# Last group of the row norm before the sixteen-hop stage: its scaling moves from the scalar engine to the vector engine, with a shorter warm-up

A Trainium2 kernel in raw Bass, reviewed for correctness before it was run.

## The reference

~~~python
import numpy as np
import jax
import jax.numpy as jnp
def _softmax(x, axis=-1):
    return jax.nn.softmax(x, axis=axis)
def _gelu(x):
    return jax.nn.gelu(x, approximate=True)
def _silu(x):
    return jax.nn.silu(x)
def _sigmoid(x):
    return jax.nn.sigmoid(x)
def _layernorm(x, axis=-1, eps=1e-05):
    m = jnp.mean(x, axis=axis, keepdims=True)
    v = jnp.var(x, axis=axis, keepdims=True)
    return (x - m) / jnp.sqrt(v + eps)
def _scatter_add(tgt, idx, src, axis=0):
    return tgt.at[idx].add(src)
def _segment_sum(src, seg, n):
    return jax.ops.segment_sum(src, seg, n)
kernel_name = 'mk_gnn_resnorm_d4_gnn_r16_1fafc5'
def setup_inputs(seed: int=0):
    np.random.seed(seed)
    _w = jnp.asarray
    def _rec_inputs():
        import jax
        import jax.numpy as jnp
        _gk = jax.random.key(seed)
        x = -0.0001006 + 1 * jax.random.normal(jax.random.fold_in(_gk, 1), (3125, 96), jnp.float32)
        _s = jax.random.randint(jax.random.fold_in(_gk, 2), (25000,), 0, 3125, jnp.int32)
        _d = jax.random.randint(jax.random.fold_in(_gk, 3), (25000,), 0, 3125, jnp.int32)
        _loop = jnp.arange(3125, dtype=jnp.int32)
        src = jnp.concatenate([_s, _d, _loop])
        dst = jnp.concatenate([_d, _s, _loop])
        _o = jnp.argsort(dst, stable=True)
        src = src[_o]
        dst = dst[_o]
        edge_attr_32 = 0.000196303 + 1.00016 * jax.random.normal(jax.random.fold_in(_gk, 11), (53125, 32), jnp.float32)
        return (x, src, dst, edge_attr_32)
    x, src, dst, edge_attr_32 = _rec_inputs()
    def _L0_gnn_setup():
        import jax, jax.numpy as jnp
        import numpy as np
        N_NODES = 3125
        N_FEAT = 96
        N_EDGES = 50000
        K_HOPS = 2
        key = jax.random.key(seed)
        k1, k2 = jax.random.split(key)
        x = jax.random.normal(k1, (N_NODES, N_FEAT), dtype=jnp.float32)
        edge_index = jax.random.randint(k2, (2, N_EDGES), 0, N_NODES, dtype=jnp.int64)
        return {'x': x, 'edge_index': edge_index}
    _L0_gnn_all = _L0_gnn_setup()
    _L0_gnn_in = {k: v for k, v in _L0_gnn_all.items() if k in ()}
    del _L0_gnn_all
    def _L1_gnn_setup():
        import jax, jax.numpy as jnp
        import numpy as np
        N, E = (3125, 50000)
        DIN = DOUT = 96
        DE = 32
        def _egnn_conv(x, src, dst, edge_attr, W_msg, W_edge, W_root, b):
            msg = x[src] @ W_msg + edge_attr @ W_edge
            agg = jax.ops.segment_max(msg, dst, num_segments=x.shape[0])
            agg = jnp.where(jnp.isneginf(agg), 0.0, agg)
            return agg + x @ W_root + b
        key = jax.random.key(seed)
        ks = jax.random.split(key, 10)
        rn = lambda k, sh, sc: jax.random.normal(k, sh, jnp.float32) * sc
        return {'X': rn(ks[0], (N, DIN), 1.0), 'edge_index': jax.random.randint(ks[1], (2, E), 0, N, jnp.int32), 'edge_attr': rn(ks[2], (E, DE), 1.0), 'W1_msg': rn(ks[3], (DIN, DOUT), DIN ** (-0.5)), 'W1_edge': rn(ks[4], (DE, DOUT), DE ** (-0.5)), 'W1_root': rn(ks[5], (DIN, DOUT), DIN ** (-0.5)), 'b1': jnp.zeros((DOUT,), jnp.float32), 'W2_msg': rn(ks[6], (DOUT, DOUT), DOUT ** (-0.5)), 'W2_edge': rn(ks[7], (DE, DOUT), DE ** (-0.5)), 'W2_root': rn(ks[8], (DOUT, DOUT), DOUT ** (-0.5)), 'b2': jnp.zeros((DOUT,), jnp.float32)}
    _L1_gnn_all = _L1_gnn_setup()
    _L1_gnn_in = {k: v for k, v in _L1_gnn_all.items() if k in ('W1_msg', 'W1_edge', 'W1_root', 'b1', 'W2_msg', 'W2_edge', 'W2_root', 'b2')}
    del _L1_gnn_all
    def _L2_gnn_setup():
        import jax, jax.numpy as jnp
        import numpy as np
        K = 16
        ALPHA = 0.1
        key = jax.random.key(seed)
        k1, k2 = jax.random.split(key)
        N, E, D = (3125, 50000, 96)
        x = jax.random.normal(k1, (N, D), dtype=jnp.float32)
        edge_index = jax.random.randint(k2, (2, E), 0, N, dtype=jnp.int64)
        return {'x': x, 'edge_index': edge_index}
    _L2_gnn_all = _L2_gnn_setup()
    _L2_gnn_in = {k: v for k, v in _L2_gnn_all.items() if k in ()}
    del _L2_gnn_all
    def _L3_gnn_setup():
        import jax, jax.numpy as jnp
        import numpy as np
        from jax.ops import segment_sum
        N_NODES = 3125
        N_EDGES = 50000
        D_IN = 96
        D_OUT = 96
        EPS = 1e-05
        def _gcn_conv(x, row, col, n, W, b):
            ones = jnp.ones(row.shape[0], dtype=x.dtype)
            deg = segment_sum(ones, col, num_segments=n)
            dinv = jnp.where(deg > 0, jax.lax.rsqrt(deg), 0.0)
            norm = dinv[row] * dinv[col]
            xw = x @ W
            msg = xw[row] * norm[:, None]
            return segment_sum(msg, col, num_segments=n) + b
        key = jax.random.key(seed)
        ks = jax.random.split(key, 9)
        return {'x': jax.random.normal(ks[0], (N_NODES, D_IN), dtype=jnp.float32), 'edge_index': jax.random.randint(ks[1], (2, N_EDGES), 0, N_NODES, dtype=jnp.int64), 'W1': jax.random.normal(ks[2], (D_IN, D_IN), dtype=jnp.float32) / np.sqrt(D_IN), 'b1': jax.random.normal(ks[3], (D_IN,), dtype=jnp.float32) * 0.1, 'gn_weight': 1.0 + 0.1 * jax.random.normal(ks[4], (D_IN,), dtype=jnp.float32), 'gn_bias': 0.1 * jax.random.normal(ks[5], (D_IN,), dtype=jnp.float32), 'gn_mean_scale': 1.0 + 0.1 * jax.random.normal(ks[6], (D_IN,), dtype=jnp.float32), 'W2': jax.random.normal(ks[7], (D_IN, D_OUT), dtype=jnp.float32) / np.sqrt(D_IN), 'b2': jax.random.normal(ks[8], (D_OUT,), dtype=jnp.float32) * 0.1}
    _L3_gnn_all = _L3_gnn_setup()
    _L3_gnn_in = {k: v for k, v in _L3_gnn_all.items() if k in ('W1', 'b1', 'gn_weight', 'gn_bias', 'gn_mean_scale', 'W2', 'b2')}
    del _L3_gnn_all
    return {'x': x, 'src': src, 'dst': dst, 'edge_attr_32': edge_attr_32, 'L1_gnn_W1_msg': _L1_gnn_in['W1_msg'], 'L1_gnn_W1_edge': _L1_gnn_in['W1_edge'], 'L1_gnn_W1_root': _L1_gnn_in['W1_root'], 'L1_gnn_b1': _L1_gnn_in['b1'], 'L1_gnn_W2_msg': _L1_gnn_in['W2_msg'], 'L1_gnn_W2_edge': _L1_gnn_in['W2_edge'], 'L1_gnn_W2_root': _L1_gnn_in['W2_root'], 'L1_gnn_b2': _L1_gnn_in['b2'], 'L3_gnn_W1': _L3_gnn_in['W1'], 'L3_gnn_b1': _L3_gnn_in['b1'], 'L3_gnn_gn_weight': _L3_gnn_in['gn_weight'], 'L3_gnn_gn_bias': _L3_gnn_in['gn_bias'], 'L3_gnn_gn_mean_scale': _L3_gnn_in['gn_mean_scale'], 'L3_gnn_W2': _L3_gnn_in['W2'], 'L3_gnn_b2': _L3_gnn_in['b2']}
def reference(x, src, dst, edge_attr_32, L1_gnn_W1_msg, L1_gnn_W1_edge, L1_gnn_W1_root, L1_gnn_b1, L1_gnn_W2_msg, L1_gnn_W2_edge, L1_gnn_W2_root, L1_gnn_b2, L3_gnn_W1, L3_gnn_b1, L3_gnn_gn_weight, L3_gnn_gn_bias, L3_gnn_gn_mean_scale, L3_gnn_W2, L3_gnn_b2):
    import jax
    import jax.numpy as jnp
    def _L0_gnn_ref(x, edge_index):
        import jax, jax.numpy as jnp
        import numpy as np
        N_NODES = 3125
        N_FEAT = 96
        N_EDGES = 50000
        K_HOPS = 2
        N = x.shape[0]
        loops = jnp.arange(N, dtype=edge_index.dtype)
        src = jnp.concatenate([edge_index[0], loops])
        dst = jnp.concatenate([edge_index[1], loops])
        ew = jnp.ones(src.shape[0], dtype=x.dtype)
        deg = jax.ops.segment_sum(ew, dst, num_segments=N)
        deg_inv_sqrt = jnp.where(deg > 0, jax.lax.rsqrt(deg), jnp.zeros_like(deg))
        norm = deg_inv_sqrt[src] * ew * deg_inv_sqrt[dst]
        def hop(h):
            return jax.ops.segment_sum(norm[:, None] * h[src], dst, num_segments=N)
        h = x
        for _ in range(K_HOPS):
            h = hop(h)
        return h
    def _L1_gnn_ref(X, edge_index, edge_attr, W1_msg, W1_edge, W1_root, b1, W2_msg, W2_edge, W2_root, b2):
        import jax, jax.numpy as jnp
        import numpy as np
        N, E = (3125, 50000)
        DIN = DOUT = 96
        DE = 32
        def _egnn_conv(x, src, dst, edge_attr, W_msg, W_edge, W_root, b):
            msg = x[src] @ W_msg + edge_attr @ W_edge
            agg = jax.ops.segment_max(msg, dst, num_segments=x.shape[0])
            agg = jnp.where(jnp.isneginf(agg), 0.0, agg)
            return agg + x @ W_root + b
        src, dst = (edge_index[0], edge_index[1])
        c1 = jax.nn.leaky_relu(_egnn_conv(X, src, dst, edge_attr, W1_msg, W1_edge, W1_root, b1))
        c2 = jax.nn.leaky_relu(_egnn_conv(c1, src, dst, edge_attr, W2_msg, W2_edge, W2_root, b2))
        return c2
    def _L2_gnn_ref(x, edge_index):
        import jax, jax.numpy as jnp
        import numpy as np
        K = 16
        ALPHA = 0.1
        N = x.shape[0]
        loop = jnp.arange(N, dtype=edge_index.dtype)
        row = jnp.concatenate([edge_index[0], loop])
        col = jnp.concatenate([edge_index[1], loop])
        deg = jax.ops.segment_sum(jnp.ones_like(col, dtype=x.dtype), col, num_segments=N)
        deg_inv_sqrt = jnp.where(deg > 0, jax.lax.rsqrt(jnp.maximum(deg, 1e-30)), 0.0)
        norm = (deg_inv_sqrt[row] * deg_inv_sqrt[col])[:, None]
        h = x
        for _ in range(K):
            h_neighbors = jax.ops.segment_sum(norm * h[row], col, num_segments=N)
            h = (1.0 - ALPHA) * h_neighbors + ALPHA * x
        return h
    def _L3_gnn_ref(x, edge_index, W1, b1, gn_weight, gn_bias, gn_mean_scale, W2, b2):
        import jax, jax.numpy as jnp
        import numpy as np
        from jax.ops import segment_sum
        N_NODES = 3125
        N_EDGES = 50000
        D_IN = 96
        D_OUT = 96
        EPS = 1e-05
        def _gcn_conv(x, row, col, n, W, b):
            ones = jnp.ones(row.shape[0], dtype=x.dtype)
            deg = segment_sum(ones, col, num_segments=n)
            dinv = jnp.where(deg > 0, jax.lax.rsqrt(deg), 0.0)
            norm = dinv[row] * dinv[col]
            xw = x @ W
            msg = xw[row] * norm[:, None]
            return segment_sum(msg, col, num_segments=n) + b
        n = x.shape[0]
        loops = jnp.arange(n, dtype=edge_index.dtype)
        row = jnp.concatenate([edge_index[0], loops])
        col = jnp.concatenate([edge_index[1], loops])
        h = _gcn_conv(x, row, col, n, W1, b1)
        mean = jnp.mean(h, axis=0)
        hc = h - gn_mean_scale * mean
        var = jnp.mean(hc * hc, axis=0)
        h = gn_weight * hc * jax.lax.rsqrt(var + EPS) + gn_bias
        h = jax.nn.relu(h)
        return _gcn_conv(h, row, col, n, W2, b2)
    edge_index = jnp.stack([src, dst])
    x = _layernorm(x + _L0_gnn_ref(x, edge_index), axis=-1)
    x = _layernorm(x + _L1_gnn_ref(x, edge_index, edge_attr_32, L1_gnn_W1_msg, L1_gnn_W1_edge, L1_gnn_W1_root, L1_gnn_b1, L1_gnn_W2_msg, L1_gnn_W2_edge, L1_gnn_W2_root, L1_gnn_b2), axis=-1)
    x = _layernorm(x + _L2_gnn_ref(x, edge_index), axis=-1)
    x = _layernorm(x + _L3_gnn_ref(x, edge_index, L3_gnn_W1, L3_gnn_b1, L3_gnn_gn_weight, L3_gnn_gn_bias, L3_gnn_gn_mean_scale, L3_gnn_W2, L3_gnn_b2), axis=-1)
    return x
_drawn_inputs = setup_inputs
def setup_inputs(seed=0):
    import zlib
    import numpy as np
    out = dict(_drawn_inputs(seed))
    spreads = {'L1_gnn_b1': (0.0, 0.1), 'L1_gnn_b2': (0.0, 0.267)}
    factors = {}
    for name, (base, spread) in spreads.items():
        noise = np.random.default_rng([zlib.crc32(name.encode()), seed]).standard_normal(out[name].shape)
        drawn = base * np.exp(spread * noise) if base else spread * noise
        out[name] = jnp.asarray(drawn.astype(out[name].dtype))
    for name, factor in factors.items():
        out[name] = (out[name] * factor).astype(out[name].dtype)
    return out
~~~

## The kernel before

This version passed the check below.

Parts that the change does not touch are left out, as marked.

~~~python
import concourse.bass as bass
from concourse import mybir
from contextlib import ExitStack, contextmanager
F32 = mybir.dt.float32
F16 = mybir.dt.float16
BF16 = mybir.dt.bfloat16
I32 = mybir.dt.int32
ALU = mybir.AluOpType
ACT = mybir.ActivationFunctionType
X_AXIS = mybir.AxisListType.X
N, F, E = 3125, 96, 53125
P = 125
T = N // P
C = E // P
SRC_MID = N // 2
YS = 16.0
LO = 2048.0
NEG = -3.0e38
MAGIC = 1.5 * 2.0 ** 23
W = 5
S = P // W
NW = N // W
Q = 128
GN = -(-NW // Q)
WIN = 125
HOT = P + 1
PADS = 3 * (E + 2 * WIN) // P
BW = 4
RB = 5
SPARE = 1800
PAD = 2000.0
TURN_AT = (1, 4, 5, 6)
DIGIT_AT = 8
STEPS_AT = 9
ATW = N + 3
BLK = 4
BANK = 512
G = 5
GE = G * P
WEIGHTS_AT = 227808
HB = 7
WAVE = 2 * HB
HB_FIRST = 5
EPS = 1e-5
ET = 128
NE_T = 416
EP = NE_T * ET
CH = 104
GT = 4
GW = GT * ET
IT = 16
N_IT = NE_T // IT
FROM_POOL = 11
RESULTS_BEFORE = {0: (0, 1), 2: (2,), 4: (3,), 7: (4,)}
CHUNKS = tuple(range(3 * h, 3 * h + 3) for h in range(7)) + (range(21, 25),)
NC = len(CHUNKS)
SLOTS = (0, 3, 6, 9)
RING = 13
ACCS = 4
AHEAD = 3
EARLY = 2 * FROM_POOL
STATES_EARLY = 1
BACK_AT = -(-4 * N // 32) * 32
CUTS = (0, 6, 12, 18, 22, T)
N_STORED = 32 * (len(CUTS) - 1)
CLEARED = 16
AE = 4 * 32
HP = 80
NPREP = 50
DEEP = 3
PREP = 32 * E // (HP * NPREP)
WHOLE = P // 16 * 16
# ... lines 73 to 80 left out
def phase_semaphores(nc):
    made = []
    def sem(name):
        made.append(nc.alloc_semaphore(name=name))
# ... lines 85 to 88 left out
def build(nc, x, src, dst, src_cols, ea_t, w, out):
    top = ExitStack()
    with top:
        def keep(name, shape, dt):
            return top.enter_context(nc.sbuf_tensor(name, shape, dt))
        def sem(name):
            return top.enter_context(nc.semaphore(name))
# ... lines 96 to 106 left out
        ev_d = nc.dram_tensor("edge_values", (2 * E + 2 * WIN, 3), F16).ap()
        start_d = nc.dram_tensor("window_starts", (1, GN * Q), I32).ap()
        mask_d = nc.dram_tensor("segment_mask", (1, EP), BF16).ap()
        src_d = nc.dram_tensor("sources", (1, EP), F16).ap()
        y_d = nc.dram_tensor("messages", (N, 2 * F), F16).ap()
        root_d = nc.dram_tensor("root_parked", (P, T, F), F32).ap()
        scan_d = nc.dram_tensor("running_max", (EP + 1, F), F32).ap()
        xs_d = nc.dram_tensor("state_parked", (P, T, F), F32).ap()
# ... lines 115 to 119 left out
        ctx["ea_d"] = nc.dram_tensor("attr_halves", (2, 32, E), F16).ap()
# ... lines 121 to 134 left out
        with ExitStack() as s1:
            ring_hot = s1.enter_context(nc.sbuf_tensor("conv_hot", [P, RING, (IT - FROM_POOL) * ET], F16))
# ... lines 137 to 155 left out
        with ExitStack() as st:
# ... lines 157 to 162 left out
            hops(ctx, "g2", hs, h, 1.0, 0.0, 1, bias="g_b2", norm=xs, out=node_view(out))
def bc(ap, n):
    return ap.unsqueeze(2).to_broadcast([ap.shape[0], ap.shape[1], n])
def node_view(dram):
    return dram.rearrange("(t p) f -> p t f", p=P)
def build_counts(c, src, dst, xs, x):
    nc, at, table, ident, ident16 = c["nc"], c["at"], c["table"], c["ident"], c["ident16"]
    deg = c["deg"]
    with ExitStack() as st:
        sem = st.enter_context(phase_semaphores(nc))
        def sb(name, shape, dt=F32):
            return st.enter_context(nc.sbuf_tensor(f"b_{name}", shape, dt))
# ... lines 175 to 216 left out
        ring = st.enter_context(nc.psum_tensor("count_ps", [128, RB, BANK], F32))
        ps_key = st.enter_context(nc.psum_tensor("key_ps", [128, BANK], F32))
        ps_misc = st.enter_context(nc.psum_tensor("misc_ps", [128, BANK], F32))
        ps_deg = st.enter_context(nc.psum_tensor("deg_ps", [128, BANK], F32))
# ... lines 221 to 247 left out
        with nc.Block() as block:
# ... lines 249 to 332 left out
            def _(act):
# ... lines 334 to 340 left out
                def signs_of(g):
                    act.wait_ge(s_row[g], 16)
                    act.activation(signs[g], dst_row[g], ACT.Sign, scale=-1.0, bias=lo_dst[:, g:g + 1],
                                   accum_out=sign_sum[:, g:g + 1]).then_inc(s_signs, 1)
                def keys_of(g):
                    gs = slice(g * Q, (g + 1) * Q)
                    act.wait_ge(s_turned, g + 1)
                    act.copy(keys[:, :, gs, :], ps_key[0:WIN, 0:2 * Q].rearrange("p (a q) -> p a q", q=Q).unsqueeze(3).to_broadcast([WIN, 2, Q, 2]))
                    act.copy(within[:, gs], ps_key[0:WIN, 2 * Q:3 * Q]).then_inc(s_keys, 1)
                act.wait_ge(s_src, 32)
                act.copy(srcf, si).then_inc(s_srcf, 1)
# ... lines 352 to 372 left out
            def _(pe):
# ... lines 374 to 382 left out
                def turn(g):
# ... lines 384 to 386 left out
                    if g:
                        pe.wait_ge(s_keys, g)
                    pe.matmul(lo, rows[:, g, :, 0], ident16[:, :], start=True, stop=True)
                    pe.matmul(key, rows[:, g, :, 1], ident16[:, :], start=True, stop=False)
                    pe.matmul(key, rows[:, g, :, 2], ident25[:, :], start=False, stop=False)
                    pe.matmul(key, minus[:, 0, :], bases, start=False, stop=True)
                    pe.matmul(off_ps, rows[:, g, :, 2], ident16[:, :], start=True, stop=False)
                    pe.matmul(off_ps, minus[:, 1, :], bases, start=False, stop=True).then_inc(s_turned, 1)
                def own(m):
                    lo, hi = m * BW * W, min((m + 1) * BW * W, N)
                    by_dst = ring[:, m % RB, 0:T * (hi - lo)].rearrange("p (d t) -> p t d", t=T)
                    for t in range(lo // P, (hi - 1) // P + 1):
                        a, b = max(lo, t * P), min(hi, (t + 1) * P)
                        last = pe.matmul(by_dst[:, t, a - lo:b - lo], ident16[0:P, :], ident16[0:P, a - t * P:b - t * P],
                                         start=False, stop=True, skip_group_check=True)
                    return last
# ... lines 403 to 436 left out
                pe.matmul(ps_misc[0:P, 0:T], tri[0:1, :], start_f[:, :], start=False, stop=True).then_inc(s_end, 1)
                stay_warm(pe, ps_key, ident16, 12)
            @block.vector
            def _(v):
# ... lines 441 to 450 left out
                ch(v.tensor_scalar(ident[:, :], lane[:, :], row_no[:, :], None, ALU.is_equal))
                v.tensor_copy(ident16[:, :], ident[:, :])
                v.tensor_scalar(ident25[:, :], ident[:, :], float(T), None, ALU.mult)
                v.tensor_scalar(tri[:, :], lane[0:P, 0:P], row_no[0:P, :], None, ALU.is_ge).then_inc(s_tri, 1)
# ... lines 455 to 542 left out
                ch(v.tensor_tensor(c["dinv"][:, :], y, e, ALU.mult))
                v.tensor_scalar(c["dinv_lo"][:, :], c["dinv"][:, :], LO, None, ALU.mult)
                v.scalar_tensor_tensor(c["dsqrt"][:, :], loops, 1.0 / LO, c["dinv"][:, :], ALU.mult, ALU.mult)
                v.wait_ge(s_end, 1)
                v.tensor_scalar(c["ends"][:, 0, :], ps_misc[0:P, 0:T], 1.0, 0.0, ALU.subtract, ALU.max)
def stay_warm(pe, bank, ident16, n):
    for _ in range(n):
        pe.matmul(bank[:, 0:128], ident16[:, :], ident16[:, :], start=True, stop=True, skip_group_check=True)
def row_vector(c, name, n):
    return c["w"][name].rearrange("(o f) -> o f", o=1).to_broadcast([n, F])
def hop_state(c, st, tag, teleports=True):
    nc = c["nc"]
    def sb(name, shape, dt):
        return st.enter_context(nc.sbuf_tensor(f"{tag}_{name}", shape, dt))
    u1 = c["conv_rows"] if teleports else sb("u1", [P, T, 2 * F], F16)
    h = dict(u=[c["rows16"][0:P, :, :], u1[0:P, :, :]], uf=sb("uf", [P, T, F], F32),
             cf=sb("cf", [P, T], F32), cl=sb("cl", [P, T], F32), banks=HB if teleports else HB_FIRST)
    if teleports:
# ... lines 561 to 567 left out
class AttrHalves:
    def __init__(self, c, st, tag, weights):
        def sb(name, dt):
            return st.enter_context(c["nc"].sbuf_tensor(f"{tag}_{name}", [HP, DEEP, PREP], dt))
# ... lines 572 to 622 left out
class RowNorm:
    def __init__(self, c, st, tag, xs, sq, n=G):
        self.c, self.xs, self.n = c, xs, n
        nc = c["nc"]
        self.sq = sq
        self.mean, self.var = (
            st.enter_context(nc.sbuf_tensor(f"{tag}_{k}", [P, n], F32)) for k in ("mean", "var"))
        self.s_mid, self.s_sq, self.s_var, self.s_root = (c["sem"](f"{tag}_{k}") for k in ("mid", "sq", "var", "root"))
        self.groups = 0
        self.s_scale = c["sem"](f"{tag}_scale")
        self.y = st.enter_context(nc.sbuf_tensor(f"{tag}_ys", [P, T], F32))
    def centre(self, v, ch, g, h):
        x = self.xs[:, g * self.n:(g + 1) * self.n, :]
        ch(v.tensor_tensor(x, x, h, ALU.add))
        ch(v.reduce_sum(self.mean[:, :], x, X_AXIS))
        ch(v.tensor_scalar(self.mean[:, :], self.mean[:, :], 1.0 / F, None, ALU.mult))
        v.tensor_tensor(x, x, bc(self.mean[:, :], F), ALU.subtract).then_inc(self.s_mid, 1)
    def spread(self, v, ch, g):
        v.wait_ge(self.s_sq, g + 1)
        ch(v.reduce_sum(self.var[:, :], self.sq, X_AXIS))
        v.tensor_scalar(self.var[:, :], self.var[:, :], 1.0 / F, EPS, ALU.mult, ALU.add).then_inc(self.s_var, 1)
    def scale(self, v, ch, g):
        y, gs = self.y[:, g * self.n:(g + 1) * self.n], slice(g * self.n, (g + 1) * self.n)
        v.wait_ge(self.s_root, g + 1)
        ch(v.reciprocal(y, y))
        newton(v, ch, y, self.e[:, :], self.var[:, :])
        v.tensor_tensor(self.y_lo[:, gs], y, self.c["dinv_lo"][:, gs], ALU.mult).then_inc(self.s_scale, 1)
    def gpsimd(self, pool, g, s_read, s_done):
        x, y = (a[:, g * self.n:(g + 1) * self.n] for a in (self.xs, self.y))
        pool.wait_ge(s_read, g + 1)
        pool.tensor_tensor(x, x, bc(y, F), ALU.mult).then_inc(s_done, 1)
    def scalar(self, act, g):
        act.wait_ge(self.s_mid, g + 1)
        act.activation(self.sq, self.xs[:, g * self.n:(g + 1) * self.n, :], ACT.Square).then_inc(self.s_sq, 1)
        act.wait_ge(self.s_var, g + 1)
        act.activation(self.y[:, g * self.n:(g + 1) * self.n], self.var[:, :], ACT.Sqrt).then_inc(self.s_root, 1)
class TileNorm:
    def __init__(self, c, st, tag, xs, junk):
        self.xs, self.junk = xs, junk
        nc = c["nc"]
        self.total, self.less, self.sq = (st.enter_context(nc.sbuf_tensor(f"{tag}_{k}", [P, T], F32)) for k in ("total", "less", "sq"))
        self.var, self.y, self.e = (st.enter_context(nc.sbuf_tensor(f"{tag}_{k}", [P, G], F32)) for k in ("var", "y", "e"))
        self.s_x, self.s_sum, self.s_less, self.s_sq, self.s_var, self.s_root = (
            c["sem"](f"{tag}_{k}") for k in ("x", "sum", "less", "sq", "var", "root"))
    def total_of(self, act, t):
        act.wait_ge(self.s_x, t + 1)
        act.activation(self.junk[:, t, :], self.xs[:, t, :], ACT.Identity, accum_out=self.total[:, t:t + 1]).then_inc(self.s_sum, 1)
    def squares_of(self, act, t):
        act.wait_ge(self.s_less, t + 1)
        act.activation(self.junk[:, t, :], self.xs[:, t, :], ACT.Square, bias=self.less[:, t:t + 1],
                       accum_out=self.sq[:, t:t + 1]).then_inc(self.s_sq, 1)
# ... lines 674 to 695 left out
def hops(c, tag, h, x0, keep, teleport, count, norm=None, bias=None, out=None, halves=None, later=False):
    nc, sem, at = c["nc"], c["sem"], c["at"]
    u, uf, clo, cf, cl = (h[n] for n in ("u", "uf", "clo", "cf", "cl"))
    xa = h["xa"] if teleport else None
    NG, banks = T // G, h["banks"]
    with ExitStack() as st:
        ps = st.enter_context(nc.psum_tensor(f"{tag}_ps", [128, banks, BANK], F32))
        idle = st.enter_context(nc.psum_tensor(f"{tag}_idle", [128, BANK], F32))
        s_ch, s_pre, s_prehi, s_cl, s_b = (sem(f"{tag}_{n}") for n in ("ch", "pre", "prehi", "cl", "b"))
        s_pe, s_clo, s_w, s_uf, s_hi, s_u = (sem(f"{tag}_{n}") for n in ("pe", "clo", "w", "uf", "hi", "u"))
        s_out, s_stored = sem(f"{tag}_out"), sem(f"{tag}_stored")
        rn = TileNorm(c, st, f"{tag}_n", norm, u[count % 2][:, :, :].bitcast(F32)) if norm is not None else None
        b_sb = h["wide"][:, 0:F] if bias else None
        def program(one):
# ... lines 710 to 712 left out
        with nc.Block() as block:
# ... lines 714 to 719 left out
            def _(sp):
# ... lines 721 to 724 left out
                if out is not None:
                    for g in range(NG):
                        sp.wait_ge(s_out, g + 1)
                        for ps in (slice(0, WHOLE), slice(WHOLE, P)):
                            sp.dma_start(out[ps, g * G:(g + 1) * G, :], norm[ps, g * G:(g + 1) * G, :]).then_inc(s_stored, 16)
                    if not later:
                        sp.wait_ge(s_stored, 32 * NG)
# ... lines 732 to 734 left out
            def _(pe):
# ... lines 736 to 738 left out
                def one(hop, t, n, last_hop):
# ... lines 740 to 746 left out
                    last.then_inc(s_pe, 1)
                stay_warm(pe, idle, c["ident16"], 20)
                pe.wait_ge(s_w, banks)
                for g in range(NG):
# ... lines 751 to 757 left out
                if halves:
                    stay_warm(pe, idle, c["ident16"], 125)
            @block.scalar
            def _(act):
                for g in range(NG):
                    gs = slice(g * G, (g + 1) * G)
                    act.wait_ge(s_pre, g + 1)
                    act.activation(u[0][:, gs, 0:F], uf[:, gs, :], ACT.Copy, scale=1.0 / LO).then_inc(s_prehi, 1)
                if xa is not None:
                    act.activation(xa, uf[:, :, :], ACT.Copy, scale=teleport).then_inc(s_prehi, 1)
                act.wait_ge(s_cl, 1)
                def one(hop, t, n, last_hop):
                    b = t % banks
                    act.wait_ge(s_pe, n)
                    act.wait_ge(s_w, n)
                    act.activation(clo[:, b, :], ps[0:P, b, F:2 * F], ACT.Copy, scale=cl[:, t:t + 1]).then_inc(s_clo, 1)
                    if not last_hop:
                        if xa is not None:
                            act.wait_ge(s_uf, n)
                        else:
                            act.wait_ge(s_w, n + banks)
                        act.activation(u[(hop + 1) % 2][:, t, 0:F], uf[:, t, :], ACT.Copy, scale=1.0 / LO).then_inc(s_hi, 1)
                    elif rn:
                        if t >= 1:
                            rn.total_of(act, t - 1)
                        if t >= 2:
                            rn.squares_of(act, t - 2)
                        if t >= G + 2 and t % G == 2:
                            rn.root_of(act, t // G - 1)
                program(one)
                if rn:
                    rn.total_of(act, T - 1)
                    rn.squares_of(act, T - 2)
                    rn.squares_of(act, T - 1)
                    rn.root_of(act, NG - 1)
            @block.vector
            def _(v):
                ch = Chain(v, s_ch)
                dinv = c["dinv"]
                for g in range(NG + 1):
                    if g < NG:
                        gs = slice(g * G, (g + 1) * G)
                        v.tensor_tensor(uf[:, gs, :], x0[:, gs, :], bc(c["dinv_lo"][:, gs], F), ALU.mult).then_inc(s_pre, 1)
                    if g:
                        gs = slice((g - 1) * G, g * G)
                        v.wait_ge(s_prehi, g)
                        v.scalar_tensor_tensor(u[0][:, gs, F:2 * F], u[0][:, gs, 0:F], -LO, uf[:, gs, :],
                                               ALU.mult, ALU.add).then_inc(s_u, G)
                ch(v.scalar_tensor_tensor(cf[:, :], dinv[:, :], LO * keep, dinv[:, :], ALU.mult, ALU.mult))
# ... lines 807 to 811 left out
                if bias:
                    for g in range(NG):
                        gs = slice(g * G, (g + 1) * G)
                        ch(v.tensor_tensor(norm[:, gs, :], norm[:, gs, :], b_sb[:, :].unsqueeze(1).to_broadcast([P, G, F]), ALU.add))
                def one(hop, t, n, last_hop):
                    b = t % banks
                    v.wait_ge(s_clo, n)
                    v.scalar_tensor_tensor(uf[:, t, :], ps[0:P, b, 0:F], cf[:, t:t + 1], clo[:, b, :],
                                           ALU.mult, ALU.add).then_inc(s_w, 1)
                    v.wait_ge(s_w, n + banks)
                    if xa is not None:
                        v.tensor_tensor(uf[:, t, :], uf[:, t, :], xa[:, t, :], ALU.add).then_inc(s_uf, 1)
                    if not last_hop:
                        v.wait_ge(s_hi, n)
                        v.scalar_tensor_tensor(u[(hop + 1) % 2][:, t, F:2 * F], u[(hop + 1) % 2][:, t, 0:F], -LO,
                                               uf[:, t, :], ALU.mult, ALU.add).then_inc(s_u, 1)
                        return
                    if xa is not None:
                        v.wait_ge(s_uf, n)
                    if rn is None:
                        v.tensor_scalar(uf[:, t, :], uf[:, t, :], c["dsqrt"][:, t:t + 1], None, ALU.mult)
                        return
                    v.scalar_tensor_tensor(norm[:, t, :], uf[:, t, :], c["dsqrt"][:, t:t + 1], norm[:, t, :],
                                           ALU.mult, ALU.add).then_inc(rn.s_x, 1)
                    if t >= 1:
                        rn.mean_of(v, t - 1)
                    if t >= G + 1 and t % G == 1:
                        rn.var_of(v, t // G - 1)
                    if t >= G + 2 and t % G == 2:
                        rn.finish(v, ch, t // G - 1).then_inc(s_out, 1)
                program(one)
                if rn:
                    rn.mean_of(v, T - 1)
                    rn.var_of(v, NG - 1)
                    rn.finish(v, ch, NG - 1).then_inc(s_out, 1)
        return s_stored, 32 * NG
def node_product(c, tag, xs, w1, w2=None, bias=None, hs=None, first=None, y16=None, conv=None, parked=None, head=None, weights=None):
# ... lines 849 to 854 left out
    with ExitStack() as st:
        def sb(name, shape, dt=F32):
            return st.enter_context(nc.sbuf_tensor(f"{tag}_{name}", shape, dt))
        wc = first.wc if first else weights.wc if weights else sb("w", [F, m])
        xt = sb("xt", [F, N]) if w2 else hs["wide"][0:F, :]
        y = y16 if w2 else hs["uf"]
        b_row = weights.b_row if weights else sb("b_row", [P, F]) if w2 else None
        wf = weights.edge_w if weights else sb("edge_w", [AE, F]) if head else None
# ... lines 863 to 868 left out
        pt = st.enter_context(nc.psum_tensor(f"{tag}_pt", [128, 3, BANK], F32))
        py = st.enter_context(nc.psum_tensor(f"{tag}_py", [128, 4, BANK], F32))
        idle = st.enter_context(nc.psum_tensor(f"{tag}_idle", [128, BANK], F32))
# ... lines 872 to 875 left out
        NT = len(turns)
# ... lines 877 to 882 left out
        with nc.Block() as block:
# ... lines 884 to 906 left out
            def _(pe):
# ... lines 908 to 922 left out
                if conv:
                    stay_warm(pe, idle, c["ident16"], 80)
                for i in range(NT if graph_norm else 2):
                    turn(i)
# ... lines 927 to 933 left out
                if graph_norm:
                    stay_warm(pe, idle, c["ident16"], 110)
                done = NT if graph_norm else 2
                for b, r in enumerate(batches):
# ... lines 938 to 949 left out
                    last.then_inc(s_y, 1)
                stay_warm(pe, idle, c["ident16"], 16)
            @block.scalar
            def _(act):
# ... lines 954 to 957 left out
                if graph_norm:
# ... lines 959 to 977 left out
                    for r in turns:
                        piece = xt[0:F, r.start * P:r.stop * P]
                        act.activation(piece, piece, ACT.Relu, bias=col[:, 5:6], scale=col[:, 4:5]).then_inc(s_n, 1)
                elif not w2:
                    for i in range(NT):
# ... lines 983 to 985 left out
                if w2:
# ... lines 987 to 991 left out
                    for b, r in enumerate(batches):
# ... lines 993 to 997 left out
                        act.wait_ge(s_y, b + 1)
                        act.activation(y[:, r.start:r.stop, 0:F], of(r, slice(0, F)), ACT.Copy, scale=YS).then_inc(s_hi, 1)
                        if b >= 2 and left[0][1] <= batches[b - 2].stop:
                            park(*left.pop(0))
# ... lines 1002 to 1066 left out
class LastWeights:
    def __init__(self, c, st, tag, w, first, bias):
        def sb(name, shape):
            return st.enter_context(c["nc"].sbuf_tensor(f"{tag}_{name}", shape, F32))
# ... lines 1071 to 1079 left out
class ConvHead:
    def __init__(self, c, st):
        def sb(name, shape, dt):
            return st.enter_context(c["nc"].sbuf_tensor(f"head_{name}", shape, dt))
        TE = (IT - FROM_POOL) * ET
# ... lines 1085 to 1118 left out
def edge_conv(c, tag, y, result, head, sem, ends=False):
    nc, ident, ident16, ea_d = c["nc"], c["ident"], c["ident16"], c["ea_d"]
    idx_all = c["idx_all"]
    TAKEN = IT - FROM_POOL
    TE = TAKEN * ET
    NB = -(-TAKEN // 2)
    last_it = N_IT - 1
    LEFT = E - (EP - GW)
    LEFT_TAKEN = E - (EP - TE)
    by_dma = [list(range(g * GT, min(g * GT + GT, FROM_POOL))) for g in range(-(-FROM_POOL // GT))]
    from_dma = [min(GT, max(0, FROM_POOL - g * GT)) for g in range(GT)]
    with ExitStack() as st:
        def sb(name, shape, dt):
            return st.enter_context(nc.sbuf_tensor(f"{tag}_{name}", shape, dt))
# ... lines 1133 to 1145 left out
        msg = st.enter_context(nc.psum_tensor(f"{tag}_msg", [128, 2, BANK], F32))
        acc = st.enter_context(nc.psum_tensor(f"{tag}_taken", [128, ACCS, BANK], F32))
        tr = st.enter_context(nc.psum_tensor(f"{tag}_tr", [128, 2, BANK], F32))
# ... lines 1149 to 1160 left out
        with nc.Block(no_gpsimd_drain=True) as block:
# ... lines 1162 to 1227 left out
            def _(pe):
                def messages(i, g):
# ... lines 1230 to 1238 left out
                    for j in range(GT):
                        t = g * GT + j
                        to = msg[0:F, k, j * ET:(j + 1) * ET]
                        row = gat[:, i % 2, t, :] if t < FROM_POOL else taken_rows(t - FROM_POOL, 1)[:, 0, :]
                        pe.matmul(to, row[:, 0:F], ident16[:, :], start=False, stop=False)
                        last = pe.matmul(to, row[:, F:2 * F], ident16[:, :], start=False, stop=(j == GT - 1))
                    last.then_inc(s_msg, 1)
                def take(i, h):
# ... lines 1247 to 1282 left out
                pe.wait_ge(head.s_we, 2)
                stay_warm(pe, tr[:, 0, :], ident16, 12)
                takes(0, *range(NC))
                for i in range(N_IT):
# ... lines 1287 to 1358 left out
            def _(act):
# ... lines 1360 to 1367 left out
                def send_back(i, g):
                    n = i * GT + g
                    act.wait_ge(s_st[g % 2], 32 * i + 16 * (g // 2) + 16)
                    act.wait_ge(s_tr, n + (GT + 1))
                    act.activation(back[:, g % 2, :], tr[0:ET, g % 2, 0:GT * F], ACT.Copy, scale=1.0 / YS).then_inc(s_back, 1)
                    act.wait_ge(s_back, n + (GT + 1))
                    act.dma_start(scan_v[n, :, :, :],
# ... lines 1375 to 1427 left out
def sixteen_and_one(c, tag, h, conv, norm, keep, teleport, count, last):
    nc, sem, at = c["nc"], c["sem"], c["at"]
    u, uf, xa, clo, cf, cl, cf_next, cl_next = (h[n] for n in ("u", "uf", "xa", "clo", "cf", "cl", "cf_next", "cl_next"))
    NG = T // G
    with ExitStack() as st:
        ps = st.enter_context(nc.psum_tensor(f"{tag}_ps", [128, HB, BANK], F32))
        idle = st.enter_context(nc.psum_tensor(f"{tag}_idle", [128, BANK], F32))
        s_ch, s_pre, s_prehi, s_cl, s_xa = (sem(f"{tag}_{n}") for n in ("ch", "pre", "prehi", "cl", "xa"))
        s_pe, s_clo, s_w, s_uf, s_hi, s_u, s_normed = (sem(f"{tag}_{n}") for n in ("pe", "clo", "w", "uf", "hi", "u", "normed"))
        rn = RowNorm(c, st, f"{tag}_r", norm, clo[:, 0:G, :])
        tn = TileNorm(c, st, f"{tag}_n", norm, xa)
        rn.y_lo, rn.e = tn.total, tn.e
        def group(g):
            return slice(g * G, (g + 1) * G)
        def place(hop, t):
# ... lines 1443 to 1447 left out
            return ps[0:P, bank, at_col + half * F:at_col + (half + 1) * F]
        with nc.Block() as block:
            @block.gpsimd
            def _(pool):
                pool.sem_inc(s_w, HB)
                conv.gpsimd(pool)
                for g in range(NG):
                    rn.gpsimd(pool, g, s_pre, s_normed)
            @block.sync
            def _(sp):
                for g in range(STATES_EARLY, NG):
                    conv.load_root(sp, g)
                    if g == STATES_EARLY:
                        conv.stored(sp)
                    conv.load_state(sp, g)
                last.sync(sp)
            @block.tensor
            def _(pe):
                def product(hop, t, k):
                    bank, at_col = place(hop, t)
                    return pe.matmul(ps[:, bank, at_col:at_col + 2 * F], at[:, k, t * P:t * P + 128], u[hop % 2][:, k, :],
                                     start=(k == 0 and at_col == 0), stop=(k == T - 1), skip_group_check=True)
                def wave():
                    for g in range(NG):
                        stay_warm(pe, idle, c["ident16"], 8 if g else 280)
                        pe.wait_ge(s_u, g * G + G)
                        for t in range(WAVE):
                            if g == 0 and t < HB:
                                pe.wait_ge(s_w, t + 1)
                            for k in range(g * G, g * G + G):
                                last = product(0, t, k)
                            if g == NG - 1 and t % 2:
                                last.then_inc(s_pe, 2)
                    for t in range(WAVE, T):
                        pe.wait_ge(s_w, min(t + 1, HB + 2 * (t - WAVE) + 2))
                        for k in range(T):
                            last = product(0, t, k)
                        last.then_inc(s_pe, 1)
                wave()
                for hop in range(1, count + 1):
                    by_group = HB if hop == count else 0
                    for g in range(NG if by_group else 0):
                        pe.wait_ge(s_u, hop * T + g * G + G)
                        for t in range(HB):
                            if g == 0:
                                pe.wait_ge(s_w, hop * T + t + 1)
                            for k in range(g * G, g * G + G):
                                last = product(hop, t, k)
                            if g == NG - 1:
                                last.then_inc(s_pe, 1)
                    for t in range(by_group, T):
                        pe.wait_ge(s_w, hop * T + t + 1)
                        for k in range(T):
                            if t == 0:
                                pe.wait_ge(s_u, hop * T + k + 1)
                            last = product(hop, t, k)
                        last.then_inc(s_pe, 1)
            @block.scalar
            def _(act):
                def high(g, n):
                    act.wait_ge(s_pre, n)
                    act.activation(u[0][:, group(g), 0:F], uf[:, group(g), :], ACT.Copy, scale=1.0 / LO).then_inc(s_prehi, 1)
                conv.stored(act)
                def scaled_by(g):
                    act.wait_ge(rn.s_scale, g + 1)
                    for t in range(g * G, g * G + G):
                        last = act.activation(uf[:, t, :], norm[:, t, :], ACT.Copy, scale=rn.y_lo[:, t:t + 1])
                    last.then_inc(s_pre, 1)
                    high(g, g + 1)
                for g in range(NG):
                    rn.scalar(act, g)
                    if g:
                        scaled_by(g - 1)
                scaled_by(NG - 1)
                act.activation(xa, uf[:, :, :], ACT.Copy, scale=teleport).then_inc(s_xa, 1)
                act.wait_ge(s_cl, 2)
                for hop in range(count + 1):
                    for t in range(T):
                        n = hop * T + t + 1
                        b = (n - 1) % HB
                        act.wait_ge(s_pe, n)
                        act.wait_ge(s_w, n)
                        act.activation(clo[:, b, :], result(hop, t, 1), ACT.Copy,
                                       scale=(cl if hop < count else cl_next)[:, t:t + 1]).then_inc(s_clo, 1)
                        if hop < count - 1:
                            act.wait_ge(s_uf, n)
                            act.activation(u[(hop + 1) % 2][:, t, 0:F], uf[:, t, :], ACT.Copy, scale=1.0 / LO).then_inc(s_hi, 1)
                        elif hop == count - 1:
                            if t >= 1:
                                tn.total_of(act, t - 1)
                            if t >= 2:
                                tn.squares_of(act, t - 2)
                            if t >= G + 2 and t % G == 2:
                                tn.root_of(act, t // G - 1)
                            if t >= G + 3 and t % G == 3:
                                high(t // G - 1, NG + t // G)
                    if hop == count - 1:
                        tn.total_of(act, T - 1)
                        tn.squares_of(act, T - 2)
                        tn.squares_of(act, T - 1)
                        tn.root_of(act, NG - 1)
                        high(NG - 1, 2 * NG)
            @block.vector
            def _(v):
                ch = Chain(v, s_ch)
                dinv = c["dinv"]
                def scaled(g):
                    v.tensor_tensor(uf[:, group(g), :], norm[:, group(g), :], bc(c["dinv_lo"][:, group(g)], F), ALU.mult).then_inc(s_pre, 1)
                def low(g, n):
                    v.wait_ge(s_prehi, n)
                    v.scalar_tensor_tensor(u[0][:, group(g), F:2 * F], u[0][:, group(g), 0:F], -LO, uf[:, group(g), :],
                                           ALU.mult, ALU.add).then_inc(s_u, G)
                for g in range(NG + 1):
                    if g < NG:
                        conv.vector(v, ch, g)
                    if g == 0:
                        conv.stored(v)
                        for to, low_to, by in ((cf, cl, keep), (cf_next, cl_next, 1.0)):
                            ch(v.scalar_tensor_tensor(to[:, :], dinv[:, :], LO * by, dinv[:, :], ALU.mult, ALU.mult))
                            v.tensor_scalar(low_to[:, :], to[:, :], 1.0 / LO, None, ALU.mult).then_inc(s_cl, 1)
                    if g:
                        rn.spread(v, ch, g - 1)
                    if g < NG:
                        v.wait_ge(conv.s_state[g], 32)
                        rn.centre(v, ch, g, conv.res[0:P, group(g), :])
                    if g:
                        rn.scale(v, ch, g - 1)
                    if g >= 2:
                        low(g - 2, g - 1)
                low(NG - 1, NG)
                v.wait_ge(s_cl, 2)
                for hop in range(count + 1):
                    for t in range(T):
                        n = hop * T + t + 1
                        b = (n - 1) % HB
                        v.wait_ge(s_clo, n)
                        v.scalar_tensor_tensor(uf[:, t, :], result(hop, t, 0), (cf if hop < count else cf_next)[:, t:t + 1],
                                               clo[:, b, :], ALU.mult, ALU.add).then_inc(s_w, 1)
                        v.wait_ge(s_w, n + HB)
                        if hop == count:
                            v.tensor_scalar(uf[:, t, :], uf[:, t, :], c["dsqrt"][:, t:t + 1], None, ALU.mult)
                            continue
                        v.tensor_tensor(uf[:, t, :], uf[:, t, :], xa[:, t, :], ALU.add).then_inc(s_uf, 1)
                        if hop < count - 1:
                            v.wait_ge(s_hi, n)
                            v.scalar_tensor_tensor(u[(hop + 1) % 2][:, t, F:2 * F], u[(hop + 1) % 2][:, t, 0:F], -LO,
                                                   uf[:, t, :], ALU.mult, ALU.add).then_inc(s_u, 1)
                            continue
                        v.wait_ge(s_uf, n)
                        if t == 0:
                            v.wait_ge(s_normed, NG)
                        v.scalar_tensor_tensor(norm[:, t, :], uf[:, t, :], c["dsqrt"][:, t:t + 1], norm[:, t, :],
                                               ALU.mult, ALU.add).then_inc(tn.s_x, 1)
                        if t >= 1:
# ... lines 1602 to 1615 left out
_WEIGHTS = {"W1_msg": "L1_gnn_W1_msg", "W1_edge": "L1_gnn_W1_edge", "W1_root": "L1_gnn_W1_root", "b1": "L1_gnn_b1",
# ... lines 1617 to 1619 left out
def kernel(**inputs):
# ... lines 1621 to 1634 left out
    aps = {n: nc.dram_tensor("in_" + n, a.shape, mybir.dt.from_np(a.dtype), kind="ExternalInput").ap()
           for n, a in arrays.items()}
    out = nc.dram_tensor("out_x", (N, F), F32, kind="ExternalOutput").ap()
# ... lines 1638 to 1641 left out
~~~

## The change

The row norm ahead of the sixteen hops works on five groups of five tiles, and the scalar engine used to form each group's scaled state `uf` with five small activations. For the last group nothing is left to overlap with, so the vector engine now forms it with one broadcast `tensor_tensor` right after it has computed `y_lo`. This saves the handoff through `s_scale` and five activation overheads on the critical path. The scalar engine then only makes the high half, and the tensor engine's first warm-up run is cut from 280 to 240 matmuls to match the earlier start.

~~~diff
--- before.py
+++ after.py
@@ -645,9 +645,10 @@
         y, gs = self.y[:, g * self.n:(g + 1) * self.n], slice(g * self.n, (g + 1) * self.n)
         v.wait_ge(self.s_root, g + 1)
         ch(v.reciprocal(y, y))
         newton(v, ch, y, self.e[:, :], self.var[:, :])
-        v.tensor_tensor(self.y_lo[:, gs], y, self.c["dinv_lo"][:, gs], ALU.mult).then_inc(self.s_scale, 1)
+        last = v.tensor_tensor(self.y_lo[:, gs], y, self.c["dinv_lo"][:, gs], ALU.mult)
+        return last if g == T // self.n - 1 else last.then_inc(self.s_scale, 1)
     def gpsimd(self, pool, g, s_read, s_done):
         x, y = (a[:, g * self.n:(g + 1) * self.n] for a in (self.xs, self.y))
         pool.wait_ge(s_read, g + 1)
         pool.tensor_tensor(x, x, bc(y, F), ALU.mult).then_inc(s_done, 1)
@@ -1468,9 +1469,9 @@
                     return pe.matmul(ps[:, bank, at_col:at_col + 2 * F], at[:, k, t * P:t * P + 128], u[hop % 2][:, k, :],
                                      start=(k == 0 and at_col == 0), stop=(k == T - 1), skip_group_check=True)
                 def wave():
                     for g in range(NG):
-                        stay_warm(pe, idle, c["ident16"], 8 if g else 280)
+                        stay_warm(pe, idle, c["ident16"], 8 if g else 240)
                         pe.wait_ge(s_u, g * G + G)
                         for t in range(WAVE):
                             if g == 0 and t < HB:
                                 pe.wait_ge(s_w, t + 1)
@@ -1517,9 +1518,9 @@
                 for g in range(NG):
                     rn.scalar(act, g)
                     if g:
                         scaled_by(g - 1)
-                scaled_by(NG - 1)
+                high(NG - 1, NG)
                 act.activation(xa, uf[:, :, :], ACT.Copy, scale=teleport).then_inc(s_xa, 1)
                 act.wait_ge(s_cl, 2)
                 for hop in range(count + 1):
                     for t in range(T):
@@ -1570,9 +1571,13 @@
                     if g < NG:
                         v.wait_ge(conv.s_state[g], 32)
                         rn.centre(v, ch, g, conv.res[0:P, group(g), :])
                     if g:
-                        rn.scale(v, ch, g - 1)
+                        ready = rn.scale(v, ch, g - 1)
+                    if g == NG:
+                        ch(ready)
+                        v.tensor_tensor(uf[:, group(g - 1), :], norm[:, group(g - 1), :], bc(rn.y_lo[:, group(g - 1)], F),
+                                        ALU.mult).then_inc(s_pre, 1)
                     if g >= 2:
                         low(g - 2, g - 1)
                 low(NG - 1, NG)
                 v.wait_ge(s_cl, 2)
~~~

## The check

The check is the build for the chip, then a run in the instruction-level simulator with its race detector on. The run must end, and the outputs must be finite and agree with the reference within bounds. The ways it can end:

A. it passes
B. a data race: two accesses to the same memory (SBUF, PSUM or DRAM) that nothing orders, a PSUM bank conflict among them
C. a semaphore race: a wait that different increments can meet, or an increment or clear that is not ordered with a wait and can change what the wait sees
D. deadlock or hang: instructions wait on each other for ever, whether the build finds the cycle, the simulator stops, or the run times out
E. NaN or inf turns up in an output or on the way
F. wrong values: finite, but they differ from the reference by more than the check allows
G. a read of memory that was never written or still holds another tile's data, or an access out of bounds
H. the build refuses the kernel: no space, an operand or instruction that the hardware rules do not allow, or a check of the builder such as low-precision accumulation
I. the chip stops the program with an error

## The review, before the run

The numbers are `T=25`, `G=5`, `NG=5`, and `RowNorm.n` is 5. So `T // self.n - 1` is 4, the last group.

**`s_scale`.** It now gets four increments, for groups 0 to 3. The only waits are in `scaled_by(0..3)`, for 1 to 4. Balanced.

**Vector read-after-write on `y_lo`.** The Trainium skill's VectorE page says that program order alone does not make this safe. `ch(ready)` chains the write before the new `tensor_tensor` reads it. `ready` carries no other increment at g = 4, and the other trips never use the returned value. Safe.

**`norm` group 4.** `centre(4)` wrote it. The vector engine has since waited for `s_sq` ≥ 5, which follows `s_mid` ≥ 5. Safe.

**`uf` group 4.** The vector engine writes it after its own `conv.stored(v)`. The scalar engine reads it after `s_pre` ≥ 5, and `low(4, 5)` after `s_prehi` ≥ 5. Threshold 5 needs all five increments, so these are ordered. The read of the whole `uf` into `xa` comes later on the scalar engine. Safe.

**Shapes and numerics.** The operands are [125, 5, 96] fp32 with a broadcast [125, 5] factor, the form that `scaled` already uses. The product is the same.

**Warm-up.** 240 instead of 280 matmuls into `idle` touch no semaphore. Safe.

**`s_pre`, the doubtful place.** In this phase all five increments used to come from the scalar engine, in order. Now increments 1 to 4 come from `scaled_by(0..3)` and one from the vector engine. The later increments towards `2 * NG` belong to the last of the sixteen hops and are far behind.

What the vector engine has waited for when it issues its increment:
- At g = 4, `low(2, 3)` waited for `s_prehi` ≥ 3, so the first three scalar increments are behind it.
- At g = 5, `spread(4)` waits for `s_sq` ≥ 5 and `scale(4)` for `s_root` ≥ 5.
- `low(3, 4)`, which waits for `s_prehi` ≥ 4, is the first wait that covers the scalar engine's fourth increment. It stands after the new `tensor_tensor(...).then_inc(s_pre, 1)`.

On the scalar engine, trip g = 4 runs `rn.scalar(act, 4)` first, which raises `s_root` to 5, and only then `scaled_by(3)`. Once `s_root` is 5, two streams run with nothing between them:
- scalar: five activations for group 3, then `s_pre` + 1;
- vector: reciprocal, Newton, `y_lo`, the 480-element product, then `s_pre` + 1.

With `s_pre` at 3, either increment can make it 4. Two waits ask for 4:
- `high(3, 4)` on the scalar engine. If the vector increment meets it, `u[0]` is made from `uf` group 3 before those activations are known to have landed.
- `rn.gpsimd(pool, 3, s_pre, s_normed)`. If the vector increment meets it, the pool engine multiplies `norm` group 3 in place while `scaled_by(3)` may still be reading it.

The timings do not settle it. From the ScalarE page's costs, five 96-column activations with a pointer scale take roughly 1.4 µs. The vector product alone is about 0.66 µs, plus several short chained operations. The two finishes are close, and no semaphore fixes their order.

By contrast, `s_w` also has two sources, but the pool's `sem_inc(s_w, HB)` must land before any vector increment can be reached, through PE, `s_pe` and `s_clo`. No such path exists here. A separate semaphore for the last group, or placing the new product after `low(3, 4)`, would close it.

A checker that looks at who can meet a wait reports the semaphore. One that follows only memory would report `norm` or `uf` of group 3. There is no deadlock, since the total count is unchanged and the vector increment at g = 5 waits for `s_sq` and `s_root`, which the scalar engine raises before `scaled_by(3)`.

Least trust: `.then_inc(s_pre, 1)` on the vector engine at g = NG.

A 10%, B 12%, C 73%, D 1%, E 0.5%, F 2%, G 0.5%, H 0.5%, I 0.5%

Forecast: C.

## The result

The version failed with a semaphore race.

~~~text
SemaphoreRace: Activation (I-36904) waits for semaphore $226 l2_pre >= 4, which can be met by Activation (I-36902) (incremented it to 4) and also by DVE (I-39226) (incremented it to 5): on hardware the wait may pass after either.
~~~

## The repair

A later version passed the same check. Against the failing version:

~~~diff
--- before.py
+++ after.py
@@ -1513,18 +1513,20 @@
                     act.wait_ge(rn.s_scale, g + 1)
                     for t in range(g * G, g * G + G):
                         last = act.activation(uf[:, t, :], norm[:, t, :], ACT.Copy, scale=rn.y_lo[:, t:t + 1])
                     last.then_inc(s_pre, 1)
                     high(g, g + 1)
                 for g in range(NG):
                     rn.scalar(act, g)
                     if g:
                         scaled_by(g - 1)
+                act.wait_ge(rn.s_scale, NG)
+                act.sem_inc(s_pre, 1)
                 high(NG - 1, NG)
                 act.activation(xa, uf[:, :, :], ACT.Copy, scale=teleport).then_inc(s_xa, 1)
                 act.wait_ge(s_cl, 2)
                 for hop in range(count + 1):
                     for t in range(T):
                         n = hop * T + t + 1
                         b = (n - 1) % HB
                         act.wait_ge(s_pe, n)
                         act.wait_ge(s_w, n)
@@ -1570,19 +1572,19 @@
                         rn.spread(v, ch, g - 1)
                     if g < NG:
                         v.wait_ge(conv.s_state[g], 32)
                         rn.centre(v, ch, g, conv.res[0:P, group(g), :])
                     if g:
                         ready = rn.scale(v, ch, g - 1)
                     if g == NG:
                         ch(ready)
                         v.tensor_tensor(uf[:, group(g - 1), :], norm[:, group(g - 1), :], bc(rn.y_lo[:, group(g - 1)], F),
-                                        ALU.mult).then_inc(s_pre, 1)
+                                        ALU.mult).then_inc(rn.s_scale, 1)
                     if g >= 2:
                         low(g - 2, g - 1)
                 low(NG - 1, NG)
                 v.wait_ge(s_cl, 2)
                 for hop in range(count + 1):
                     for t in range(T):
                         n = hop * T + t + 1
                         b = (n - 1) % HB
                         v.wait_ge(s_clo, n)
~~~

## Which parts matter

Each of these was run through the same check:

- only the part of the repair at lines 1522 to 1522 (from `high(NG - 1, NG)`) of the failing version: failed with a semaphore race, as before
- only the part of the repair at lines 1579 to 1579 (from `ALU.mult).then_inc(s_pre, 1)`) of the failing version: deadlocked ("DeadlockException: Deadlock detected! / simulate(): machine quiescent with 43 timeline(s) still parked — deadlock: /   core 0 I-25120: parked on SemWait { wait: SyncWait { sync_type: semaphore, id: 226, ant_name: Some("l2_pre"), wait_mode: sem_ge_imm, wait_value: Some(5), wait_reg: None }, receive_overhead_ns: 35 }")

## Why

**The fault.** The change gives `s_pre` a second source in this phase. Before it, all five increments of this phase came from the scalar engine, one per `scaled_by(g)`. After it, `scaled_by(0)` to `scaled_by(3)` give four, and the vector engine gives the fifth with its new product: `ALU.mult).then_inc(s_pre, 1)`. A wait for a count of 4 cannot tell the two sources apart.

**What orders the vector increment.** At g = 4 the vector engine runs `low(2, 3)`, which waits for `s_prehi` ≥ 3. The first three scalar increments are therefore behind it. At g = 5 it runs `rn.spread(v, ch, 4)`, `rn.scale(v, ch, 4)` and the new product. The waits there on another engine are for `s_sq` ≥ 5 and `s_root` ≥ 5.

The scalar engine raises both in `rn.scalar(act, 4)`, which stands before `scaled_by(3)` in trip g = 4. So they say nothing about the fourth scalar increment. The first vector wait that covers it is `low(3, 4)`, and that stands after the product.

**How the message arises.** With the count at 3, the scalar increment for group 3 and the vector increment for group 4 are unordered. Either can make it 4. The scalar engine's wait for 4 is in `high(3, 4)`, the only call of `high` in this phase with n = 4. In the simulated run the scalar increment came first ("incremented it to 4") and the vector one second ("incremented it to 5"). The report concerns the other order, which nothing excludes. The pool's `rn.gpsimd(pool, 3, s_pre, s_normed)` has the same doubtful wait, but the message does not name it.

**The repair.** It has two parts, and both are needed.
- The product now ends in `.then_inc(rn.s_scale, 1)`. `s_scale` again gets five increments, all from the vector engine.
- The scalar engine runs `act.wait_ge(rn.s_scale, NG)` and `act.sem_inc(s_pre, 1)` before `high(NG - 1, NG)`.

The fifth `s_pre` increment is now on the scalar engine, after `high(3, 4)` in program order. That call has already waited for `s_pre` ≥ 4, so the fifth increment cannot come before the fourth. It also follows the product, through `s_scale` ≥ 5, so a count of 5 still means that `uf` group 4 is written. This is a cure: the missing order now exists.

**The runs of parts.** The scalar lines alone still race, because the vector engine still increments `s_pre`. They would also leave the wait for `s_scale` ≥ 5 with only four increments; no run reports that.

The vector line alone removes the fifth `s_pre` increment. Two waits for 5 remain: the pool's, in `rn.gpsimd(pool, 4, ...)`, and the scalar engine's, in `high(NG - 1, NG)`. Nothing supplies the fifth count. The vector engine stops in turn at `low(NG - 1, NG)`, which needs the `s_prehi` increment of that same `high`. The tool shows a wait for `l2_pre` at 5. It names no engine, but its number, I-25120, lies far below I-36904, the scalar engine's wait for 4 in the failing version. The pool's block stands before the tensor and scalar blocks in the code, so the wait shown is most likely the pool's.

**Not involved.** The warm-up of 240, the returned value of `scale` and `ch(ready)` remain in the version that passed.

**Not settled.** No run shows the vector increment arriving first, nor what the output values of the failing version were.

## On a chip

It could do harm: if the vector increment came first, the pool engine could multiply `norm` group 3 in place while `scaled_by(3)` still reads it, and `high(3, 4)` could read `uf` group 3 before its last writes land. This rests on the code's waits, and for the same-engine read on the Trainium skill's VectorE page, which measured stale reads without a semaphore between neighbouring vector operations, and for a scalar engine accumulator output used as the next operation's scale; a plain scalar engine read like this one is not among its measurements. Nothing shown says how often a chip would take that order.

## The review in hindsight

The review chose C and named the line. The deciding step was to ask which waits the vector engine had passed when it issued its increment. It found `s_prehi` ≥ 3 from `low(2, 3)`, and found that `low(3, 4)` "stands after the new `tensor_tensor(...).then_inc(s_pre, 1)`". It also saw that `rn.scalar(act, 4)` raises `s_root` before `scaled_by(3)` runs, so `s_root` ≥ 5 gives no cover. This left one threshold, 4, that two sources could meet, which is the threshold in the message.

The total count was right, and the review did not stop there. It set aside `s_w`, which also has two sources, because a path orders them.

Its two suggested cures, a separate semaphore or the product after `low(3, 4)`, were not run. The repair took a third way and sent the signal through `s_scale`.

## What to carry to other kernels

When work moves from one engine to another and takes its semaphore increment along, list the increments by engine and ask of every threshold which of them can be the one that meets it. A correct total is not enough: here five increments still met waits up to five, and the wait for 4 raced. Here the place was closed by letting the new engine signal the old one, which makes the increment after a wait that covers its earlier ones. Wherever this is copied, check that the waits in front of the increment cover all the work that the new count stands for, on both engines. Move both ends together: one half alone raced here, and the other half alone deadlocked.
